# A change to a kernel

A Trainium2 kernel in raw Bass. Each change is traced through the code before it is run; then its result is given, and at the end why.

## The inputs

From the reference program:

~~~python
kernel_name = 'mk_seq_postln_d1_jaxref_r8_218c4b'
~~~

The reference program's inputs, by name, type and shape:

~~~text
L0_attn_x: float32 [16, 256, 128]
L0_attn_ln0_w: float32 [128]
L0_attn_ln0_b: float32 [128]
L0_attn_ln1_w: float32 [128]
L0_attn_ln1_b: float32 [128]
L0_attn_ln2_w: float32 [128]
L0_attn_ln2_b: float32 [128]
L0_attn_time_decay: float32 [128]
L0_attn_time_first: float32 [128]
L0_attn_tmk: float32 [128]
L0_attn_tmv: float32 [128]
L0_attn_tmr: float32 [128]
L0_attn_Wk: float32 [128, 128]
L0_attn_Wv: float32 [128, 128]
L0_attn_Wr: float32 [128, 128]
L0_attn_Wo: float32 [128, 128]
L0_attn_cmk: float32 [128]
L0_attn_cmr: float32 [128]
L0_attn_Wfk: float32 [512, 128]
L0_attn_Wfr: float32 [128, 128]
L0_attn_Wfv: float32 [128, 512]
L0_ffn_Ws1: float32 [128, 512]
L0_ffn_bs1: float32 [512]
L0_ffn_Ws2: float32 [256, 128]
L0_ffn_bs2: float32 [128]
L0_ffn_We1: float32 [12, 128, 768]
L0_ffn_be1: float32 [12, 768]
L0_ffn_We2: float32 [12, 384, 128]
L0_ffn_be2: float32 [12, 128]
L0_ffn_Wr: float32 [128, 12]
L0_ffn_br: float32 [12]
~~~

## The kernel

This version passes the check below. Parts that the changes do not touch are left out, as marked.

~~~python
import concourse.bass as bass
from concourse import mybir
from contextlib import ExitStack
def build(nc, x, out, vecs, rows, sqw, wfk, wfv, wrt, ws1, ws2, we1, we2, be1, be2, bs2):
    F32, BF16 = mybir.dt.float32, mybir.dt.bfloat16
    I32, U32 = mybir.dt.int32, mybir.dt.uint32
    ALU = mybir.AluOpType
    ACT = mybir.ActivationFunctionType
    AX = mybir.AxisListType
    ds = bass.ds
    B, T, C = x.shape
    P = 128
    N = B * T
    NT = N // P
    CT = 4
    CH = NT // CT
    W = CT * P
    SQ = W // T
    E = we1.shape[0]
    HR = we2.shape[1]
    HK = HR // P
    H1 = 2 * HR
    HF = wfk.shape[1] // P
    HS = ws2.shape[0] // P
# ... lines 25 to 37 left out
    BATCH = ((0, 2), (2, 4), (4, 6), (6, 8))
    BT = 2 * CT
    x_v = x.rearrange("b t c -> (b t) c").rearrange("(n p) c -> p n c", p=P)
    out_v = out.rearrange("b t c -> (b t) c").rearrange("(n p) c -> p n c", p=P)
# ... lines 42 to 47 left out
    ctx = ExitStack()
    with ctx:
        def sb(name, shape, dt=F32):
            return ctx.enter_context(nc.sbuf_tensor(name, shape, dt))
        def sem(name):
            return ctx.enter_context(nc.semaphore(name))
        rows_all = sb("rows_all", [P, NT, RW])
        x_all = rows_all[:, :, 0:C]
        x0_all = sb("x0_all", [P, NT, C])
        xnT_all = sb("xnT_all", [P, N])
        y_first = x0_all
        y_second = xnT_all[:, :].rearrange("p (n c) -> p n c", c=C)
        flat = x0_all[:, :, :].rearrange("p n c -> p (n c)")
        zero_row = x0_all[:, NT - 1, :]
        pad_cols = x0_all[:, NT - CT:NT - 1, :].rearrange("p n c -> p (n c)")[:, 0:PADS * (RW - C)].rearrange("p (i c) -> p i c", c=RW - C)
        we1_sb = sb("we1_sb", [P, E, H1])
        we2_sb = sb("we2_sb", [P, E, HK, C])
        BE2, BS2 = 0, E * C
# ... lines 66 to 76 left out
        NB = (E * C + C) // P
        braw = sb("braw", [P, NB])
        bleft = sb("bleft", [P, NB])
        bleft2 = sb("bleft2", [P, NB])
        bpart = [sb(f"bpart{n}", [P, NB], BF16) for n in range(3)]
        B2 = E * C // P
# ... lines 83 to 118 left out
        which = sb("which", [P, BT])
        fall = sb("fall", [P, BT])
        rel = sb("rel", [P, BT])
        total = sb("total", [P, BT])
        w_second = sb("w_second", [P, BT])
        slot = sb("slot", [P, K, BT])
        slot_i = sb("slot_i", [P, K, NT], U32)
        half = sb("half", [P, CT])
        eps4 = sb("eps4", [P, CT])
        minus4 = sb("minus4", [P, CT])
        wait_here = sb("wait_here", [1, 1])
        lg = sb("lg", [P, NT, E])
# ... lines 131 to 144 stand in the diff
        ab = tmp("ab", [P, 2, SQ, T + 1])
        gap = tmp("gap", [P, 2, W])
        below_p = tmp("below_p", [P, 2, W])
        below_m = tmp("below_m", [P, 2, W])
        e_plus = tmp("e_plus", [P, 2, W])
        e_minus = tmp("e_minus", [P, 2, W])
        old_in_state, new_in_output = e_plus[:, 0, :], e_plus[:, 1, :]
        new_in_state, old_in_output = e_minus[:, 0, :], e_minus[:, 1, :]
        e2v = tmp("e2v", [P, W])
        new_v = tmp("new_v", [P, W])
        nd = tmp("nd", [P, 2, W])
        th = tmp("th", [P, W])
        rec = tmp("rec", [P, W])
        yT = tmp("yT", [P, W])
        x1c = tmp("x1c", [P, CT, C])
        z2 = tmp("z2", [P, CT, C])
        h2T = tmp("h2T", [P, SQ, T + 1])
        h2k = tmp("h2k", [P, SQ, T])
        xk2 = tmp("xk2", [P, W])
        kf = tmp("kf", [P, HF, W])
        th2 = tmp("th2", [P, W])
        x2c = tmp("x2c", [P, W])
        s13 = tmp("s13", [P, CT, C])
        x3c = tmp("x3c", [P, CT, C])
        block_buffers.close()
        bias_rows = sb("bias_rows", [P, E * C + C], BF16)
# ... lines 171 to 193 left out
        other = [sb(f"other{b}", [P, U]) for b in range(DB)]
        moved = [sb(f"moved{b}", [P, U, 2]) for b in range(DB)]
        goes = [sb(f"goes{b}", [P, U, 2]) for b in range(DB)]
        goes_to = [sb(f"goes_to{b}", [P, U], U32) for b in range(DB)]
        gsh = sb("gsh", [P, HS, W])
        ash = sb("ash", [P, HS, W])
        xg = [flat[:, m * RW:(m + 1) * RW] for m in range(XB)]
        xT = [sb(f"xT{m}", [P, P]) for m in range(U)]
        gl = [sb(f"gl{b}", [P, HR]) for b in range(2)]
        UA = 3
# ... lines 204 to 216 stand in the diff
        s = {}
        for n in ("w_loaded mix_w_ready x_loaded consts pool_consts edges scaled "
                  "bn0 bn1 bn2 bn3 pow0 pow1 pow2 pow3 nmr0 nmr1 nmr2 nmr3 "
                  "z0_ready z0w_ready x0_ready z1_ready hT_psum hT_ready k_ready v_ready r_ready "
# ... lines 221 to 233 stand in the diff
            sp.dma_start(sq_sb[:, :, :], sqw.rearrange("s p c -> p s c")).then_inc(s["w_loaded"], 16)
            sp.dma_start(wfk_sb[:, :], wfk).then_inc(s["w_loaded"], 16)
            sp.dma_start(wfv_sb[:, :, :], wfv.rearrange("(j p) c -> p j c", p=P)).then_inc(s["w_loaded"], 16)
            sp.dma_start(wrt_sb[:, :], wrt).then_inc(s["w_loaded"], 16)
            with sp.Fori(1, CH) as c:
                sp.wait_ge(s["x_loaded"], c * 16)
                sp.dma_start(x_all[:, ds(c * CT, CT), :], x_v[:, ds(c * CT, CT), :]).then_inc(s["x_loaded"], 16)
            sp.wait_ge(s["pads_built"], 1)
            for to, lo, hi in ((pad_rows_v, 0, E), (unused_v, E, PADS)):
                sp.dma_start(to[:, :, 0:C], zero_row.unsqueeze(1).to_broadcast([P, hi - lo, C])).then_inc(s["pads_written"], 16)
                sp.dma_start(to[:, :, C:RW], pad_cols[:, lo:hi, :]).then_inc(s["pads_written"], 16)
            sp.dma_start(braw[:, 0:B2], be2.rearrange("e h -> (e h)").rearrange("(p a) -> p a", a=B2)).then_inc(s["bias_loaded"], 16)
            sp.dma_start(braw[:, B2:NB], bs2.rearrange("(p a) -> p a", a=NB - B2)).then_inc(s["bias_loaded"], 16)
            for to, of in ((be1_sb[:, :], be1),
                           (ws1_sb[:, :], ws1), (ws2_sb[:, :, :], ws2.rearrange("(j p) c -> p j c", p=P)),
                           (we1_sb[:, :, :], we1.rearrange("e d h -> d e h")),
                           (we2_sb[:, :, :, :], we2.rearrange("e (j p) c -> p e j c", p=P))):
                sp.dma_start(to, of).then_inc(s["expert_w_loaded"], 16)
        DEPTH = 8
        SENT = 33
        def pipeline(eng, turn):
            def run(i):
                def at(lag, step, *args):
                    if not isinstance(i, int) or 0 <= i - lag < CH:
                        step(i - lag, *args)
                turn(i, at)
            for i in range(CH + DEPTH):
# ... lines 261 to 264 left out
        def over(ap, n):
            return ap.unsqueeze(2).to_broadcast([P, ap.shape[1], n])
        def under(ap, n):
            return ap.unsqueeze(1).to_broadcast([P, n, ap.shape[1]])
        routed_ops = [0]
        def chosen(v, b):
            nv = nc.vector
            lo, hi = BATCH[b][0] * CT, BATCH[b][1] * CT
            m = hi - lo
            def routed_by(ins):
                routed_ops[0] += 1
                ins.then_inc(s["route"], 1)
                v.wait_ge(s["route"], routed_ops[0])
            for k, of in enumerate((lg[:, lo:hi, :], lg2[:, 0:m, :])):
                found = rows_all[:, lo:hi, CODE] if k == 0 else which[:, 0:m]
                routed_by(nv.tensor_reduce(top[k][:, 0:m], of, AX.X, ALU.max))
                routed_by(nv.tensor_tensor(eq[:, 0:m, :], of, over(top[k][:, 0:m], E), ALU.is_equal))
                routed_by(nv.tensor_tensor(eq[:, 0:m, :], eq[:, 0:m, :], under(keep_first[:, :], m), ALU.mult))
                routed_by(nv.tensor_reduce(found, eq[:, 0:m, :], AX.X, ALU.max))
                routed_by(nv.tensor_tensor(pick[k][:, 0:m, :], under(keep_first[:, :], m), over(found, E), ALU.is_equal))
                if k == 0:
                    routed_by(nv.scalar_tensor_tensor(lg2[:, 0:m, :], pick[0][:, 0:m, :], -1e30, of, ALU.mult, ALU.add))
            nv.tensor_tensor(fall[:, 0:m], top[1][:, 0:m], top[0][:, 0:m], ALU.subtract).then_inc(s["fall_ready"], 1)
            nv.tensor_tensor(sel[:, 0:m, :], pick[0][:, 0:m, :], pick[1][:, 0:m, :], ALU.add).then_inc(s["chosen"], 1)
        def placed(v, b, ps):
            nv = nc.vector
            lo, hi = BATCH[b][0] * CT, BATCH[b][1] * CT
            m = hi - lo
# ... lines 293 to 298 left out
            routed_by(nv.reciprocal(rows_all[:, lo:hi, W0], total[:, 0:m]))
            routed_by(nv.tensor_tensor(w_second[:, 0:m], rel[:, 0:m], rows_all[:, lo:hi, W0], ALU.mult))
            nv.tensor_tensor(rows_all[:, lo:hi, DW], w_second[:, 0:m], rows_all[:, lo:hi, W0], ALU.subtract)
# ... lines 302 to 310 left out
            nv.tensor_copy(slot_i[:, :, lo:hi], slot[:, :, 0:m]).then_inc(s["slots_ready"], 1)
        def fallen(a, b):
            m = (BATCH[b][1] - BATCH[b][0]) * CT
            a.wait_ge(s["fall_ready"], b + 1)
            nc.scalar.activation(rel[:, 0:m], fall[:, 0:m], ACT.Exp, scale=1.0 / TAU).then_inc(s["rel_ready"], 1)
        def prefixes(t, b, ps):
            nt = nc.tensor
            m = (BATCH[b][1] - BATCH[b][0]) * CT
# ... lines 319 to 323 left out
            for d in range(1, m + 1):
                last = add(d, ones_bf, 0, m + 1 - d, d == m)
            last.then_inc(s["prefix_ready"], 1)
        def scatter_rows(g, first, last):
            ng = nc.gpsimd
            for i in range(first, last):
                n, k = i // K, i % K
                for b, (lo, hi) in enumerate(BATCH):
                    if n == lo * CT and k == 0:
                        g.wait_ge(s["slots_ready"], b + 1)
# ... lines 334 to 341 stand in the diff
            nv.memset(h2T[:, :, 0:1], 0.0)
            nv.memset(pp[:, :, 0:1], NEG)
            nv.memset(ab[:, :, :, 0:1], 0.0)
            nv.memset(ones_bf[:, :], 1.0)
            nv.memset(ones_ex[:, :], 1.0)
            nv.memset(rows_all[:, :, C:RW], float(N))
            nv.memset(x0_all[:, NT - CT:NT, :], 0.0)
            nv.memset(ntl[:, E:EX], float(TILES))
            nv.memset(sel[:, BT:BT + 1, :], 0.0)
            nv.memset(eps4[:, :], EPS)
# ... lines 352 to 354 left out
            def prepare():
# ... lines 356 to 371 left out
                v.wait_ge(s["iotas"], 1)
# ... lines 373 to 385 left out
            def split_biases():
                v.wait_ge(s["bias_loaded"], 2 * 16)
# ... lines 388 to 393 left out
            def stats(n, tiles, c):
                bn = s["bn" + n]
                for t in range(CT):
                    last = nv.bn_stats(bst[n][:, t, :], tiles[:, t, :])
# ... lines 398 to 400 left out
                for t in range(CT):
                    last = nv.bn_aggr(mv[n][:, t, :], bst[n][:, t, :])
                last.then_inc(bn, 1)
            def stats0(c):
                after(v, "nmr0", c)
                v.wait_ge(s["x_loaded"], (c + 1) * 16)
                stats("0", x_all[:, ds(c * CT, CT), :], c)
            def stats1(c):
                after(v, "nmr1", c)
                v.wait_ge(s["x0_ready"], c + 1)
                stats("1", x0_all[:, ds(c * CT, CT), :], c)
# ... lines 412 to 485 left out
            def logits(c):
                v.wait_ge(s["logits_psum"], c + 1)
                nv.tensor_tensor(lg[:, ds(c * CT, CT), :], pT[:, 0:CT * E].rearrange("p (n e) -> p n e", e=E),
                                 br_sb.unsqueeze(1).to_broadcast([P, CT, E]), ALU.add).then_inc(s["logits_ready"], 1)
            def turn(i, at):
# ... lines 491 to 506 left out
                at(5, carried)
                at(4, maximum)
                if i == 12:
                    placed(v, 1, pT[:, PT_PREFIX])
                at(4, gaps)
                at(7, x3)
                at(7, stats3)
                at(6, mix)
                if i == 14:
                    placed(v, 2, pT[:, PT_PREFIX])
                at(5, one_over)
# ... lines 518 to 526 stand in the diff
            def apply(n, to, of):
                for t in range(CT):
                    last = na.activation(to[:, t, :], of[:, t, :], ACT.Identity,
                                         bias=nmr[n][:, t:t + 1], scale=rstd[n][:, t:t + 1])
                return last
            def norm0(c):
                a.wait_ge(s["nmr0"], c + 1)
                after(a, "z0w_ready", c)
                apply("0", z0, x_all[:, ds(c * CT, CT), :]).then_inc(s["z0_ready"], 1)
            def norm1(c):
                a.wait_ge(s["nmr1"], c + 1)
                after(a, "hT_psum", c)
                apply("1", z1, x0_all[:, ds(c * CT, CT), :]).then_inc(s["z1_ready"], 1)
# ... lines 540 to 543 left out
            def norm3(c):
                a.wait_ge(s["nmr3"], c + 1)
                a.wait_ge(s["s13_ready"], c + 1)
                apply("3", x_all[:, ds(c * CT, CT), :], x3c).then_inc(s["xn_ready"], 1)
            def affine1(c):
                a.wait_ge(s["hT_psum"], c + 1)
                after(a, "r_ready", c)
                na.activation(hT[:, :, 1:T + 1], pT[:, :].rearrange("p (q t) -> p q t", t=T), ACT.Identity,
                              bias=col(LN1B), scale=col(LN1W)).then_inc(s["hT_ready"], 1)
            def affine2(c):
# ... lines 554 to 556 left out
                na.activation(h2T[:, :, 1:T + 1], pT[:, :].rearrange("p (q t) -> p q t", t=T), ACT.Identity,
                              bias=col(LN2B), scale=col(LN2W)).then_inc(s["h2_ready"], 1)
            def affine2k(c):
                a.wait_ge(s["h2_psum"], c + 1)
                after(a, "mixed2", c)
                na.activation(h2k[:, :, :], pT[:, :].rearrange("p (q t) -> p q t", t=T), ACT.Identity,
                              bias=ln2b_cmk, scale=ln2w_cmk).then_inc(s["h2k_ready"], 1)
            def by_channel(c):
                a.wait_ge(s["xnT_psum"], c + 1)
                na.activation(xnT_all[:, ds(c * W, W)], pT[:, :], ACT.Copy).then_inc(s["xnT_ready"], 1)
            def below(c):
                a.wait_ge(s["delta_ready"], c + 1)
                after(a, "exp_ready", c)
                na.activation(below_p[:, :, :], gap[:, :, :], ACT.Relu, scale=-1.0)
                na.activation(below_m[:, :, :], gap[:, :, :], ACT.Relu).then_inc(s["gaps_ready"], 1)
            def factors(c):
                a.wait_ge(s["gaps_ready"], c + 1)
                after(a, "den_ready", c)
                na.activation(e_plus[:, :, :], below_p[:, :, :], ACT.Exp, scale=-1.0)
                na.activation(e_minus[:, :, :], below_m[:, :, :], ACT.Exp, scale=-1.0).then_inc(s["exp_ready"], 1)
            def x1(c):
# ... lines 578 to 580 left out
                na.activation(x1c[:, :, :], po[:, :].rearrange("p (n c) -> p n c", c=C), ACT.Copy).then_inc(s["x1_ready"], 1)
            def gate(c):
                a.wait_ge(s["r_ready"], c + 1)
                after(a, "y_half", c)
                na.activation(th[:, :], pr[:, :], ACT.Tanh, scale=0.5).then_inc(s["th_ready"], 1)
            def gate2(c):
                a.wait_ge(s["r2_ready"], c + 1)
                after(a, "x2_step", c)
                na.activation(th2[:, :], pr[:, :], ACT.Tanh, scale=0.5).then_inc(s["th2_ready"], 1)
            def relu(c, j):
# ... lines 591 to 593 left out
                na.activation(kf[:, j, :], pf[j % 2][:, :], ACT.Relu).then_inc(s["relu_done"], 1)
            def square(c, j):
                a.wait_ge(s["relu_done"], c * HF + j + 1)
                na.activation(kf[:, j, :], kf[:, j, :], ACT.Square).then_inc(s["sq_act"], 1)
# ... lines 598 to 620 left out
                at(3, norm1)
                at(6, affine2)
                at(6, affine2k)
                at(4, below)
                at(6, gate2)
            pipeline(a, turn)
        def over_deviation(g, ve, nm, rs, nmr_, mv_, step, c, ready):
            ng = nc.gpsimd
            ng.tensor_tensor(ve[:, :], mv_[:, :, 1], eps4[:, :], ALU.add)
            ng.tensor_tensor(nm[:, :], mv_[:, :, 0], minus4[:, :], ALU.mult).then_inc(step, 1)
            g.wait_ge(step, c * 2 + 1)
# ... lines 632 to 639 stand in the diff
            ng.affine_select(out=ident[:, :], in_=ident[:, :], compare_op=ALU.not_equal, fill=1.0,
                             base=0, pattern=[[-1, P]], channel_multiplier=1).then_inc(s["pool_consts"], 1)
            g.wait_ge(s["edges"], 1)
            ng.affine_select(out=upper[:, :], in_=ones_bf[:, :], compare_op=ALU.is_gt, fill=0.0,
                             base=0, pattern=[[1, P]], channel_multiplier=-1)
            ng.iota(lane_i[:, :], pattern=[[1, P]], base=0, channel_multiplier=0)
            ng.iota(part_i[:, :], pattern=[[1, 1]], base=0, channel_multiplier=1)
            ng.iota(token_i[:, :], pattern=[[W, CH], [1, CT]], base=0, channel_multiplier=CT)
            ng.iota(pad_i[:, :], pattern=[[P, PADS]], base=SLOTS, channel_multiplier=1)
            ng.iota(base_i[:, :], pattern=[[REGION, E]], base=0, channel_multiplier=0)
            ng.iota(keep_i[:, :], pattern=[[-1, E]], base=E, channel_multiplier=0).then_inc(s["iotas"], 1)
            def deviation(c, n):
                g.wait_ge(s["bn" + n], c * 2 + 2)
                after(g, ("z0_ready", "z1_ready", "z2_ready", "xn_ready")[int(n)], c)
                over_deviation(g, veps[n], negm[n], rstd[n], nmr[n], mv[n], s["pow" + n], c, s["nmr" + n])
            def weigh0(c):
# ... lines 656 to 659 left out
                ng.tensor_tensor(z0w[:, :, :], z0[:, :, :], ln0w.unsqueeze(1).to_broadcast([P, CT, C]),
                                 ALU.mult).then_inc(s["z0w_ready"], 1)
            def shift0(c):
                g.wait_ge(s["z0w_ready"], c + 1)
                if c == CH - 1:
                    g.wait_ge(s["pads_written"], 4 * 16)
                ng.tensor_tensor(x0_all[:, ds(c * CT, CT), :], z0w[:, :, :],
                                 ln0b.unsqueeze(1).to_broadcast([P, CT, C]), ALU.add).then_inc(s["x0_ready"], 1)
            def add_new(c):
                g.wait_ge(s["nd_ready"], c + 1)
                ng.tensor_tensor(nd[:, 0, :], nd[:, 0, :], new_v[:, :], ALU.add)
                ng.tensor_tensor(nd[:, 1, :], nd[:, 1, :], new_in_output, ALU.add).then_inc(s["den_ready"], 1)
            def residual(c):
                g.wait_ge(s["x1_ready"], c + 1)
                after(g, "x3_ready", c)
                ng.tensor_tensor(s13[:, :, :], x1c[:, :, :], x_all[:, ds(c * CT, CT), :], ALU.add).then_inc(s["s13_ready"], 1)
            def turn(i, at):
# ... lines 677 to 684 left out
                at(2, deviation, "1")
                at(5, deviation, "2")
# ... lines 687 to 711 left out
                at(6, deviation, "3")
                at(5, residual)
                if i == 10:
                    scatter_rows(g, 5, 9)
                if i == 11:
                    scatter_rows(g, 15, 16)
                if i == 12:
                    scatter_rows(g, 21, 25)
                if i == 13:
                    scatter_rows(g, 30, 31)
                at(0, deviation, "0")
# ... lines 723 to 730 stand in the diff
            t.wait_ge(s["pool_consts"], 2)
            t.wait_ge(s["edges"], 1)
            def turned(of):
                for n in range(CT):
                    last = nt.transpose(pT[:, n * P:(n + 1) * P], of[:, n, :], ident[:, :])
                return last
            readers = {"pT": None, "pr": None}
            def take_bank(bank, reader, count):
                if readers[bank]:
                    t.wait_ge(s[readers[bank][0]], readers[bank][1])
# ... lines 741 to 769 left out
            def router(c):
                t.wait_ge(s["xnT_ready"], c + 1)
                take_bank("pT", "logits_ready", c + 1)
# ... lines 773 to 775 left out
                last.then_inc(s["logits_psum"], 1)
# ... lines 777 to 801 left out
            def rwkv(c):
# ... lines 803 to 805 left out
                for n in range(CT):
                    to = po[:, n * P:(n + 1) * P]
                    nt.matmul(to, ident[:, :], x0_all[:, ds(c * CT + n, 1), :].rearrange("p a c -> p (a c)"), start=True, stop=False)
                    last = nt.matmul(to, yT[:, n * P:(n + 1) * P], sq_sb[:, 3, :], start=False, stop=True)
                last.then_inc(s["po_ready"], 1)
            def turn(i, at):
# ... lines 812 to 820 left out
                at(6, turn3)
                at(4, rwkv)
                at(6, router)
                at(5, hidden, 3)
                at(2, turn1)
                if i == 8:
                    prefix(0)
                if i == 12:
                    prefix(2)
                if i == 10:
# ... lines 831 to 837 stand in the diff
                  "fin_sum fin_ready fin_pow fin_nmr fin_out").split():
            s2[n] = sem("e_" + n)
        x_loaded2 = [sem(f"x_loaded2_{m}") for m in range(XB)]
# ... lines 841 to 847 stand in the diff
        sh_ps = banks[0:2 * HS]
# ... lines 849 to 862 stand in the diff
            for n in range(E):
                to = sp.value_load(pad_at[0:1, n:n + 1], min_val=0, max_val=E * REGION - P)
                sp.dma_start(dispatch[ds(to, P), :], pad_rows[n * P:(n + 1) * P, :]).then_inc(s2["pads_placed"], 16)
            sp.wait_ge(s2["tiles_known"], 1)
            sp.wait_ge(s["dispatched"], SLOTS // P * 16)
            sp.wait_ge(s2["pads_placed"], E * 16)
            def load_rows(n):
                at = sp.value_load(word[0:1, n:n + 1])
                row = sp.snap((at >> 4) * P).with_bounds(min_val=0, max_val=E * REGION + (UNUSED - 1) * P)
                if n >= XB:
                    sp.wait_ge(s2["goes_ready"], (n - XB) // U + 1)
                    sp.wait_ge(s2["xT_psum"], n - XB + 1)
                sp.dma_start(xg[n % XB], dispatch[ds(row, P), :]).then_inc(x_loaded2[n % XB], 16)
            def load_weights(n):
                at = sp.value_load(word[0:1, n:n + 1])
                e = sp.snap(at & 15).with_bounds(min_val=0, max_val=E - 1)
                if n >= U:
                    sp.wait_ge(s2["up_ready"], (n - U + 1) * HK)
                sp.dma_start(w1[n % U][:, :], we1_sb[:, ds(e, 1), :].rearrange("p a h -> p (a h)")).then_inc(w1_loaded[n % U], 16)
            for n in range(U):
                load_rows(n)
            for n in range(TILES):
                load_weights(n)
                if n + U < TILES:
                    load_rows(n + U)
            for m in range(YO):
                sp.wait_ge(scattered[m], len(range(m, TILES, YO)) * 16)
            sp.wait_ge(s2["sh_added"], CH)
            for c in range(CH):
# ... lines 892 to 911 stand in the diff
                at = slice(c * CT, (c + 1) * CT)
                g.wait_ge(s2["sh_taken"], c + 1)
                ng.tensor_tensor(x_all[:, at, :], x_all[:, at, :], shared_out[:, at, :], ALU.add).then_inc(s2["sh_added"], 1)
            for n in range(TILES):
# ... lines 916 to 929 stand in the diff
                done[0] += 1
                ins.then_inc(s2["tiles_step"], 1)
                v.wait_ge(s2["tiles_step"], done[0])
            def shared_act(c):
                for j in range(HS):
                    v.wait_ge(s2["sh_up"], c * HS + j + 1)
                    v.wait_ge(s2["sh_gelu"], c * HS + j + 1)
                    if j == 0:
                        after2(v, "sh_out", c)
                    nv.scalar_tensor_tensor(ash[:, j, :], sh_ps[j][:, :], col(BS1 + j), gsh[:, j, :], ALU.add,
                                            ALU.mult).then_inc(s2["sh_act"], 1)
            def find_tiles():
                tiled_by(nv.tensor_copy(pad_at[:, :], run[0:1, :]))
                v.wait_ge(s2["tiles_step"], done[0])
                tiled_by(nv.tensor_scalar(run_i[:, :], run[:, :], float(P - 1), None, ALU.add))
                nv.memset(wait_here[:, :], 0.0).then_inc(s2["rows_known"], 1)
# ... lines 946 to 957 left out
            def tell_tiles():
# ... lines 959 to 963 left out
                nv.scalar_tensor_tensor(word[:, :], lane_f[0:1, 0:TILES], 16.0, ps_tot[0:1, 0:TILES], ALU.mult,
                                        ALU.add).then_inc(s2["tiles_known"], 1)
                tiled_by(nv.tensor_copy(owner[:, 1:TILES + 1], ps_tot[0:1, P:P + TILES]))
                for lo, hi, at in ((0, U, 0), (U, SPAN, U)):
                    last = nv.tensor_tensor(owner_at[:, :, lo:hi], owner[:, at:at + TILES].rearrange("o (g m) -> o g m", m=U)[:, :, 0:hi - lo],
                                            places[:, lo:hi].unsqueeze(1).to_broadcast([1, GROUPS, hi - lo]), ALU.mult)
# ... lines 970 to 980 left out
            for c in range(2, CH):
# ... lines 982 to 997 left out
            def act_of(n):
                for j in range(HK):
# ... lines 1000 to 1002 left out
                    after2(v, "y_ready", n - UA + 1)
                    nv.scalar_tensor_tensor(actT[n % UA][:, at], ps_a[j][:, 0:P], tile_bias[:, j, n:n + 1], gl[n % 2][:, at],
                                            ALU.add, ALU.mult).then_inc(s2["act_ready"], 1)
            def give_y(n):
                after2(v, scattered[n % YO], n // YO * 16)
                v.wait_ge(s2["goes_ready"], n // U + 1)
                v.wait_ge(s2["y_ready"], n + 1)
                nv.tensor_scalar(yo[n % YO][:, :], ps_y[:, 0:C], goes[n // U % DB][:, n % U, 1:2], None, ALU.mult).then_inc(s2["yo_ready"], 1)
            v.wait_ge(s2["bias_ready"], 1)
            where_to(0)
            for n in range(TILES):
                act_of(n)
                if n > 0:
                    give_y(n - 1)
                if n % U == 2 and n + U < TILES:
# ... lines 1018 to 1036 stand in the diff
                    a.wait_ge(s2["sh_gate"], c * HS + j + 1)
                    after2(a, "sh_act", c * HS - HS + j + 1)
                    na.activation(gsh[:, j, :], sh_ps[HS + j][:, :], ACT.Gelu, bias=col(BS1 + HS + j)).then_inc(s2["sh_gelu"], 1)
            def shared_take(c):
                a.wait_ge(s2["sh_out"], c + 1)
                na.activation(shared_out[:, c * CT:(c + 1) * CT, :], sh_y[:, :].rearrange("p (n c) -> p n c", c=C), ACT.Copy).then_inc(s2["sh_taken"], 1)
            fallen(a, LAST_B)
            shared_gelu(0)
            for c in range(1, CH):
                shared_gelu(c)
                shared_take(c - 1)
                if c == 2:
                    a.wait_ge(s2["bias_psum"], 1)
                    na.activation(tile_bias[:, :, :].rearrange("p j n -> p (j n)"), ps_pre[:, 0:H1 // P * TILES],
                                  ACT.Copy).then_inc(s2["bias_ready"], 1)
            shared_take(CH - 1)
            a.wait_ge(s2["bias_ready"], 1)
            def take_x(n):
                a.wait_ge(s2["xT_psum"], n + 1)
                after2(a, "up_ready", (n - U + 1) * HK)
                na.activation(xT[n % U][:, :], ps_x[:, 0:P], ACT.Copy).then_inc(s2["xT_ready"], 1)
            def gelu_of(n):
                for j in range(HK):
                    a.wait_ge(s2["gate_ready"], n * HK + j + 1)
                    after2(a, "act_ready", (n - 2) * HK + j + 1)
                    na.activation(gl[n % 2][:, j * P:(j + 1) * P], ps_g[j][:, 0:P], ACT.Gelu,
                                  bias=tile_bias[:, HK + j, n:n + 1]).then_inc(s2["gelu_ready"], 1)
            take_x(0)
            take_x(1)
            for n in range(TILES):
                gelu_of(n)
# ... lines 1068 to 1082 stand in the diff
                return nt.matmul(to, ones_bf[:, :], bias_rows[:, ds(row, width)], start=False, stop=True)
            def shared_in(c):
                for half_, name, free in ((HS, "sh_gate", "sh_gelu"), (0, "sh_up", "sh_act")):
                    for j in range(HS):
                        after2(t, free, c * HS - HS + j + 1)
                        nt.matmul(sh_ps[half_ + j][:, :], ws1_sb[:, (half_ + j) * P:(half_ + j + 1) * P],
                                  xnT_all[:, c * W:(c + 1) * W], start=True, stop=True).then_inc(s2[name], 1)
            def shared_back(c):
                t.wait_ge(s2["sh_act"], (c + 1) * HS)
                after2(t, "sh_taken", c)
                for n in range(CT):
                    for j in range(HS):
                        nt.matmul(sh_y[:, n * P:(n + 1) * P], ash[:, j, n * P:(n + 1) * P], ws2_sb[:, j, :],
                                  start=j == 0, stop=False)
                    last = biased(sh_y[:, n * P:(n + 1) * P], BS2, C)
# ... lines 1098 to 1108 left out
            def turn_x(n):
                t.wait_ge(x_loaded2[n % XB], (n // XB + 1) * 16)
                after2(t, "xT_ready", n)
                nt.transpose(ps_x[:, 0:P], xg[n % XB][:, 0:C], ident[:, :]).then_inc(s2["xT_psum"], 1)
            def experts_of(r):
                word = t.value_load(packed[0:1, ds(r, 1)])
# ... lines 1115 to 1117 left out
            def gate_of(m, n, uses):
                t.wait_ge(s2["xT_ready"], n + 1)
                t.wait_ge(w1_loaded[m], (uses + 1) * 16)
                for j in range(HK):
                    after2(t, "gelu_ready", n * HK - HK + j + 1)
                    hidden(ps_g[j], m, HR + j * P).then_inc(s2["gate_ready"], 1)
            def up_of(m, n):
                for j in range(HK):
                    after2(t, "act_ready", n * HK - HK + j + 1)
                    hidden(ps_a[j], m, j * P).then_inc(s2["up_ready"], 1)
            def second(m, n, e):
                t.wait_ge(s2["act_ready"], n * HK + HK)
                after2(t, "yo_ready", n)
                for j in range(HK):
# ... lines 1132 to 1137 stand in the diff
            for c in range(1, CH):
                shared_in(c)
                shared_back(c - 1)
                if c == 1:
                    tell_tiles()
            shared_back(CH - 1)
            t.wait_ge(s2["code_psum"], 1)
            t.wait_ge(s2["owner_ready"], 1)
            turn_x(0)
            turn_x(1)
            t.wait_ge(s2["sh_gelu"], CH * HS)
            t.wait_ge(s2["bias_ready"], 1)
            t.wait_ge(s2["rows_moved"], 3 * 16)
            for n in range(TILES):
# ... lines 1152 to 1156 left out
                if n == 0:
                    t.wait_ge(s2["sh_taken"], CH)
# ... lines 1159 to 1163 left out
            def add_to(c, of, first=False, last=False):
                return nt.matmul(banks[c][:, :], ident[:, :], of[:, c * CT:(c + 1) * CT, :], start=first, stop=last)
            t.wait_ge(s2["sh_added"], CH)
            t.wait_ge(s2["gelu_ready"], TILES * HK)
            t.wait_ge(s2["act_ready"], TILES * HK)
            t.wait_ge(s2["xT_ready"], TILES)
            for c in (0, 1, 2, 3, 5, 6, 7):
                add_to(c, x_all, first=True)
            t.wait_ge(s2["yo_ready"], TILES)
            add_to(4, x_all, first=True)
            for c in range(CH):
# ... lines 1175 to 1180 stand in the diff
    from concourse.bass_utils import run_bass_kernel_spmd
    a = {k.removeprefix("L0_"): np.asarray(v) for k, v in inputs.items()}
    columns = [a[f"attn_{n}"] for n in ("ln1_w", "ln1_b", "ln2_w", "ln2_b", "time_decay", "time_first",
                                        "tmk", "tmv", "tmr", "cmk", "cmr")]
    columns += list(a["ffn_bs1"].reshape(-1, 128))
    arrays = {
        "x": a["attn_x"],
        "vecs": np.stack(columns, axis=1),
        "rows": np.concatenate([a["attn_ln0_w"], a["attn_ln0_b"], a["ffn_br"]]),
        "sqw": np.stack([a[f"attn_{n}"].T for n in ("Wk", "Wv", "Wr", "Wo", "Wfr")]),
        "wfk": a["attn_Wfk"].T,
# ... lines 1192 to 1207 left out
~~~

## The check

Each version is built for the chip and then run in the instruction-level simulator with its race detector on. The run must end, and the outputs must be finite and agree with the reference within bounds. A version can fail by a data race, a semaphore race, a deadlock, NaN or inf, wrong values, a read of memory that it has not written, or a refusal by the build. The simulator fills memory that was never written with NaN and refuses most reads of bytes that still belong to an earlier tile.

## Change 1, to the kernel above

~~~diff
--- before.py
+++ after.py
@@ -131,14 +131,14 @@
         block_buffers = ExitStack()
         def tmp(name, shape, dt=F32):
             return block_buffers.enter_context(nc.sbuf_tensor(name, shape, dt))
+        z0 = tmp("z0", [P, CT, C])
+        z0w = tmp("z0w", [P, CT, C])
         bst = {n: tmp(f"bst{n}", [P, CT, 6]) for n in "0123"}
         mv = {n: tmp(f"mv{n}", [P, CT, 2]) for n in "0123"}
         veps = {n: tmp(f"veps{n}", [P, CT]) for n in "0123"}
         negm = {n: tmp(f"negm{n}", [P, CT]) for n in "0123"}
         rstd = {n: tmp(f"rstd{n}", [P, CT]) for n in "0123"}
         nmr = {n: tmp(f"nmr{n}", [P, CT]) for n in "0123"}
-        z0 = tmp("z0", [P, CT, C])
-        z0w = tmp("z0w", [P, CT, C])
         z1 = tmp("z1", [P, CT, C])
         hT = tmp("hT", [P, SQ, T + 1])
         pp = tmp("pp", [P, SQ, T + 1])
@@ -204,13 +204,13 @@
         actT = [sb(f"actT{m}", [P, HR]) for m in range(UA)]
         yo = [sb(f"yo{m}", [P, C]) for m in range(YO)]
         w1 = [sb(f"w1_{m}", [P, H1]) for m in range(U)]
-        fo = [ash[:, m, :].rearrange("p (n c) -> p n c", c=C) for m in range(2)]
-        fst = [sb(f"fst{m}", [P, CT, 6]) for m in range(2)]
-        fmv = [sb(f"fmv{m}", [P, CT, 2]) for m in range(2)]
-        fve = [sb(f"fve{m}", [P, CT]) for m in range(2)]
-        fne = [sb(f"fne{m}", [P, CT]) for m in range(2)]
-        frs = [sb(f"frs{m}", [P, CT]) for m in range(2)]
-        fnm = [sb(f"fnm{m}", [P, CT]) for m in range(2)]
+        fo = [x0_all[:, c * CT:(c + 1) * CT, :] for c in range(CH)]
+        fst = [sb(f"fst{c}", [P, CT, 6]) for c in range(CH)]
+        fmv = [sb(f"fmv{c}", [P, CT, 2]) for c in range(CH)]
+        fve = [sb(f"fve{c}", [P, CT]) for c in range(CH)]
+        fne = [sb(f"fne{c}", [P, CT]) for c in range(CH)]
+        frs = [sb(f"frs{c}", [P, CT]) for c in range(CH)]
+        fnm = [sb(f"fnm{c}", [P, CT]) for c in range(CH)]
         banks = [ctx.enter_context(nc.psum_tensor(f"bank{i}", [P, 512], F32)) for i in range(8)]
         pk, pv, pr, pT, pf0, pf1, pkv, po = banks
         pf = (pf0, pf1)
@@ -221,13 +221,10 @@
                   "pp_ready delta_ready gaps_ready exp_ready ev_ready states_ready rec_ready s13_ready y_half nd_ready den_ready th_ready yT_ready "
                   "po_ready x1_ready z2_ready h2_psum h2_ready h2k_ready mixed2 fk_ready relu_done split "
                   "sq_act r2_ready th2_ready kv_ready x2_step x3_ready xn_ready xnT_psum xnT_ready "
-                  "logits_psum logits_ready expert_w_loaded bias_loaded iotas "
+                  "logits_psum logits_ready rows_zero expert_w_loaded bias_loaded iotas "
                   "pads_built pads_written route chosen fall_ready rel_ready prefix_ready slots_ready dispatched").split():
             s[n] = sem(n)
-        first_block = ExitStack()
-        block = first_block.enter_context(nc.Block())
-        @block.sync
-        def _(sp):
+        def attention_sync(sp):
             sp.dma_start(x_all[:, 0:CT, :], x_v[:, 0:CT, :]).then_inc(s["x_loaded"], 16)
             sp.dma_start(rows_sb[:, :], rows.partition_broadcast(P)).then_inc(s["w_loaded"], 16)
             sp.dma_start(v_sb[:, :], vecs).then_inc(s["w_loaded"], 16)
@@ -334,8 +331,7 @@
                 ng.indirect_dma_start(dispatch, bass.IndirectOffsetOnAxis(ap=slot_i[:, k, n:n + 1], axis=0), rows_all[:, n, :],
                                       None).then_inc(s["dispatched"], 16)
         PT_PREFIX = slice(64, 64 + (BT + 1) * E)
-        @block.vector
-        def _(v):
+        def attention_vector(v):
             nv = nc.vector
             nv = nc.vector
             nv.memset(hT[:, :, 0:1], 0.0)
@@ -518,9 +514,10 @@
                 at(5, output)
                 if i == 12:
                     split_biases()
+                if i == 13:
+                    nv.memset(bias_rows[:, :], 0.0).then_inc(s["rows_zero"], 1)
             pipeline(v, turn)
-        @block.scalar
-        def _(a):
+        def attention_scalar(a):
             na = nc.scalar
             a.wait_ge(s["w_loaded"], 6 * 16)
             na.activation(dec[:, 5:6], col(DECAY), ACT.Exp).then_inc(s["consts"], 1)
@@ -632,8 +629,7 @@
             ng.tensor_tensor(rs[:, :], ve[:, :], half[:, :], ALU.pow).then_inc(step, 1)
             g.wait_ge(step, c * 2 + 2)
             ng.tensor_tensor(nmr_[:, :], nm[:, :], rs[:, :], ALU.mult).then_inc(ready, 1)
-        @block.gpsimd
-        def _(g):
+        def attention_gpsimd(g):
             ng = nc.gpsimd
             ng.memset(ident[:, :], 0.0).then_inc(s["pool_consts"], 1)
             g.wait_ge(s["pool_consts"], 1)
@@ -723,8 +719,7 @@
                 if i == 9:
                     scatter_rows(g, 2, 3)
             pipeline(g, turn)
-        @block.tensor
-        def _(t):
+        def attention_tensor(t):
             nt = nc.tensor
             t.wait_ge(s["w_loaded"], 6 * 16)
             t.wait_ge(s["mix_w_ready"], 1)
@@ -831,7 +826,7 @@
                     prefix(1)
             pipeline(t, turn)
         s2 = {}
-        for n in ("rows_zero rows_moved shared_rows_moved rows_known pads_placed tiles_known tiles_step "
+        for n in ("rows_moved shared_rows_moved rows_known pads_placed tiles_known tiles_step "
                   "word_psum code_psum code_ready bias_psum bias_ready owner_ready goes_step goes_ready "
                   "sh_gate sh_up sh_gelu sh_act sh_out sh_taken sh_added "
                   "xT_psum xT_ready gate_ready up_ready gelu_ready act_ready y_ready yo_ready "
@@ -841,7 +836,7 @@
         scattered = [sem(f"scattered{m}") for m in range(YO)]
         w1_loaded = [sem(f"w1_loaded{m}") for m in range(U)]
         y_loaded = [sem(f"y_loaded{m}") for m in range(CH)]
-        stored = [sem(f"stored{m}") for m in range(2)]
+        stored = sem("stored")
         LAST_B = len(BATCH) - 1
         ps_g, ps_a = banks[0:HK], [banks[3], banks[5], banks[6]]
         ps_y, ps_x = banks[4], banks[7]
@@ -849,14 +844,10 @@
         sh_y, ps_code, ps_pre, ps_tot = banks[4], banks[5], banks[6], banks[7]
         shared_out = xnT_all[:, :].rearrange("p (n c) -> p n c", c=C)
         fin = [banks[c][:, :].rearrange("p (n c) -> p n c", c=C) for c in range(CH)]
-        first_block.close()
-        experts = ctx.enter_context(nc.Block())
-        @experts.sync
-        def _(sp):
-            sp.wait_ge(s2["rows_zero"], 1)
+        def experts_sync(sp):
+            sp.wait_ge(s["rows_zero"], 1)
             sp.wait_ge(s["split"], 5)
-            for lo, hi, base, zeroed, name in ((B2, NB, BS2, 1, "shared_rows_moved"), (0, B2, BE2, 2, "rows_moved")):
-                sp.wait_ge(s2["rows_zero"], zeroed)
+            for lo, hi, base, name in ((B2, NB, BS2, "shared_rows_moved"), (0, B2, BE2, "rows_moved")):
                 for n in range(3):
                     sp.dma_start(bias_rows[n:n + 1, base:base + (hi - lo) * P], bpart[n][:, lo:hi]).then_inc(s2[name], 16)
             sp.wait_ge(s2["rows_known"], 1)
@@ -892,20 +883,15 @@
                 at = slice(c * CT, (c + 1) * CT)
                 sp.dma_start(y_first[:, at, :], routed_v[:, 0, c:c + 1, :, :].rearrange("p n t c -> p (n t) c")).then_inc(y_loaded[c], 16)
                 sp.dma_start(y_second[:, at, :], routed_v[:, 1, c:c + 1, :, :].rearrange("p n t c -> p (n t) c")).then_inc(y_loaded[c], 16)
-            with sp.Fori(0, CH // 2) as r:
-                for b in range(2):
-                    sp.wait_ge(s2["fin_out"], r * 2 + b + 1)
-                    sp.dma_start(out_v[:, ds((r * 2 + b) * CT, CT), :], fo[b][:, :, :]).then_inc(stored[b], 16)
-            for b in range(2):
-                sp.wait_ge(stored[b], CH // 2 * 16)
+            for c in range(CH):
+                sp.wait_ge(s2["fin_out"], c + 1)
+                sp.dma_start(out_v[:, c * CT:(c + 1) * CT, :], fo[c][:, :, :]).then_inc(stored, 16)
+            sp.wait_ge(stored, CH * 16)
         def after2(eng, name, count):
             if not (isinstance(count, int) and count <= 0):
                 eng.wait_ge(name if not isinstance(name, str) else s2[name], count)
-        @experts.gpsimd
-        def _(g):
+        def experts_gpsimd(g):
             ng = nc.gpsimd
-            ng.memset(bias_rows[:, BS2:BS2 + C], 0.0).then_inc(s2["rows_zero"], 1)
-            ng.memset(bias_rows[:, 0:BS2], 0.0).then_inc(s2["rows_zero"], 1)
             scatter_rows(g, SENT, SLOTS // P)
             g.wait_ge(s["dispatched"], SLOTS // P * 16)
             for c in range(CH):
@@ -916,14 +902,10 @@
                 g.wait_ge(s2["yo_ready"], n + 1)
                 ng.indirect_dma_start(routed, bass.IndirectOffsetOnAxis(ap=goes_to[n // U % DB][:, n % U:n % U + 1], axis=0), yo[n % YO][:, :],
                                       None).then_inc(scattered[n % YO], 16)
-            def deviation(c, b):
+            for c in range(CH):
                 g.wait_ge(s2["fin_ready"], c * 2 + 2)
-                after2(g, "fin_out", c - 1)
-                over_deviation(g, fve[b], fne[b], frs[b], fnm[b], fmv[b], s2["fin_pow"], c, s2["fin_nmr"])
-            for c in range(CH):
-                deviation(c, c % 2)
-        @experts.vector
-        def _(v):
+                over_deviation(g, fve[c], fne[c], frs[c], fnm[c], fmv[c], s2["fin_pow"], c, s2["fin_nmr"])
+        def experts_vector(v):
             nv = nc.vector
             done = [0]
             def tiled_by(ins):
@@ -1018,19 +1000,16 @@
                     where_to(n // U + 1)
             give_y(TILES - 1)
             for c in range(CH):
-                b = c % 2
                 v.wait_ge(s2["fin_sum"], c + 1)
-                after2(v, "fin_out", c - 1)
                 for t in range(CT):
-                    last = nv.bn_stats(fst[b][:, t, :], fin[c][:, t, :])
+                    last = nv.bn_stats(fst[c][:, t, :], fin[c][:, t, :])
                 last.then_inc(s2["fin_ready"], 1)
                 v.wait_ge(s2["fin_ready"], c * 2 + 1)
                 nv.memset(wait_here[:, :], 0.0)
                 for t in range(CT):
-                    last = nv.bn_aggr(fmv[b][:, t, :], fst[b][:, t, :])
+                    last = nv.bn_aggr(fmv[c][:, t, :], fst[c][:, t, :])
                 last.then_inc(s2["fin_ready"], 1)
-        @experts.scalar
-        def _(a):
+        def experts_scalar(a):
             na = nc.scalar
             def shared_gelu(c):
                 for j in range(HS):
@@ -1068,15 +1047,12 @@
                 if n + 2 < TILES:
                     take_x(n + 2)
             for c in range(CH):
-                b = c % 2
                 a.wait_ge(s2["fin_nmr"], c + 1)
-                after2(a, stored[b], c // 2 * 16)
                 for t in range(CT):
-                    last = na.activation(fo[b][:, t, :], fin[c][:, t, :], ACT.Identity,
-                                         bias=fnm[b][:, t:t + 1], scale=frs[b][:, t:t + 1])
+                    last = na.activation(fo[c][:, t, :], fin[c][:, t, :], ACT.Identity,
+                                         bias=fnm[c][:, t:t + 1], scale=frs[c][:, t:t + 1])
                 last.then_inc(s2["fin_out"], 1)
-        @experts.tensor
-        def _(t):
+        def experts_tensor(t):
             nt = nc.tensor
             t.wait_ge(s["expert_w_loaded"], 5 * 16)
             def biased(to, row, width):
@@ -1132,6 +1108,7 @@
                     nt.matmul(ps_y[:, 0:C], actT[m][:, j * P:(j + 1) * P],
                               we2_sb[:, ds(e, 1), j, :].rearrange("p a c -> p (a c)"), start=j == 0, stop=False)
                 biased(ps_y[:, 0:C], BE2 + e * C, C).then_inc(s2["y_ready"], 1)
+            t.wait_ge(s["logits_ready"], CH)
             shared_in(0)
             prefixes(t, LAST_B, ps_tot[:, PT_PREFIX])
             t.wait_ge(s2["shared_rows_moved"], 3 * 16)
@@ -1175,6 +1152,27 @@
                 t.wait_ge(y_loaded[c], 2 * 16)
                 add_to(c, y_first)
                 add_to(c, y_second, last=True).then_inc(s2["fin_sum"], 1)
+        block = ctx.enter_context(nc.Block())
+        @block.sync
+        def _(sp):
+            attention_sync(sp)
+            experts_sync(sp)
+        @block.gpsimd
+        def _(g):
+            attention_gpsimd(g)
+            experts_gpsimd(g)
+        @block.vector
+        def _(v):
+            attention_vector(v)
+            experts_vector(v)
+        @block.scalar
+        def _(a):
+            attention_scalar(a)
+            experts_scalar(a)
+        @block.tensor
+        def _(t):
+            attention_tensor(t)
+            experts_tensor(t)
 def kernel(**inputs):
     import numpy as np
     import concourse.bacc as bacc
~~~

### Trace

1. The hunks in order.
- `z0`, `z0w` move to the head of the `tmp` group; `bst`, `mv`, `veps`, `negm`, `rstd` and `nmr` shift up.
- `fo` becomes eight slices of `x0_all`; `fst`…`fnm` become eight copies each.
- `rows_zero` moves from `s2` to `s`; both Blocks' bodies become plain functions.
- Vector gains `nv.memset(bias_rows[:, :], 0.0)` at i == 13; two GpSimd memsets go.
- `stored` becomes one semaphore, and the output loop is unrolled.
- The `first_block.close()` boundary goes.
- The final loops on GpSimd, Vector and Scalar drop their `fin_out` and `stored` waits.
- Tensor gains `t.wait_ge(s["logits_ready"], CH)`.
- One Block runs attention and then experts on each engine.

2. Sizes. `BATCH` ends at 8, so CH = 8, NT = 32, W = 512, and C = 128 since a 512-column bank is viewed as (CT, C). The pipeline runs i = 0..15. `z0` and `z0w` take 2048 bytes each per partition. `bias_rows` takes (E+1)*256 bytes. With E <= 15 it fits within those 4096 bytes.

3. Is the early memset of `bias_rows` ordered after the other engines' use of `z0` and `z0w`? Scalar writes `z0` and increments `z0_ready`. GpSimd reads `z0` in weigh0, incrementing `z0w_ready`; shift0 waits on that, reads `z0w` and increments `x0_ready`. For c = 7, Vector's stats1 does `v.wait_ge(s["x0_ready"], 8)`. `at(4, maximum)` for chunk 7 is at i = 11 and depends on that normalisation, so x0_ready = 8 was seen before i = 13. The memset has its order.

4. Readers of `bias_rows`. Sync waits `rows_zero` >= 1, then `split` >= 5, then writes rows 0..2 by DMA. The one memset covers both old column ranges, so one increment suffices for both loop passes. Tensor's `biased` in the shared path follows `shared_rows_moved` 48, and the expert path follows `rows_moved` 48. Rows 3..127 are zeros from the memset and are ordered through the same chain.

5. The main question: every buffer allocated after `block_buffers.close()` lies over attention temporaries, and no barrier separates them now. What does logits_ready = 8 imply? Backwards for chunk 7: logits on Vector <- router <- `xnT_ready` <- turn3 <- `xn_ready` (norm3) <- `nmr3` <- x3. x3 needs x2c, th2, kf, h2T, h2k, x1c, po and yT, and those need th, nd, the e factors, gap, pp, hT and z1. SQ = W // T puts whole sequences inside a chunk, so no printed last-chunk product is left unconsumed. Each engine's earlier work stands before its chunk-7 work in its queue.

6. Each engine's first expert writes. Tensor waits `logits_ready` 8 before shared_in(0). Scalar begins with `fallen(a, LAST_B)`, waiting `fall_ready` 4; `gsh` waits for `sh_gate`, which comes after Tensor's new wait. Vector has itself executed logits(7). GpSimd scatters from persistent `rows_all`. Sync writes `w1` and `xg` only after `tiles_known`, produced from Tensor and Vector expert work. All stand after the attention chain.

7. PSUM. shared_in(0) writes banks 0..3 if HS = 2, including bank 3 = `pT`. Could `placed(v, 2, pT[:, PT_PREFIX])`, at i == 14, still be reading it? prefix(2) is issued at Tensor i = 12, while `at(6, turn3)` for chunk 7 is at i = 13 and transposes over all 512 columns of `pT`. Vector's x3(7), on which that transpose depends, is `at(7, x3)` at i = 14, ahead of placed(2) there. turn3(7) needs placed(2)'s bank read finished, or the prefix values would be overwritten in the passing kernel as well; the `take_bank` arguments for that are left out. Since logits(7) follows turn3(7), logits_ready = 8 also covers the read. Banks 4..7 (`pf0`, `pf1`, `pkv`, `po`) have their last reads in kf, x3 and x1, none after x3(7). No bank collision appears.

8. State shared over batches: `sel`, `fall`, `rel`. chosen(3) overwrites `sel`; prefix(2)'s reads complete before `prefix_ready`, which placed(2) consumes on Vector first. `fall` is read by Scalar before `rel_ready`, also consumed by placed(2). fallen(3) writes `rel` only after `fall_ready` 4, behind placed(2) on Vector. The call site of chosen(3) is left out, but Vector order suffices wherever it stands after i = 14.

9. Data loaded by attention Sync without the barrier. The `pad_rows` copy needs `pads_written` 64; shift0(7) waits for that value and leads through logits to `rows_known`, which Sync awaits. `we1_sb` is read by Sync's `load_weights`; Tensor waits `expert_w_loaded` 80 before the work leading to `tiles_known`. Both chains use full DMA counts, as the Trainium skill's DMA page requires.

10. Now `fo[c]`, which is the same memory as `y_first` chunk c. Tensor reads it in `add_to(c, y_first)`, followed by the y_second matmul that increments `fin_sum`. The Trainium skill's TensorE page has matmuls complete in program order. Vector waits fin_sum c+1, GpSimd waits fin_ready 2c+2, Scalar waits fin_nmr c+1, then overwrites chunk c. A load for another chunk uses another slice. Chunk 0, 4 and 7 behave alike. The `xg` reads of that memory precede the y loads.

11. Final counters. c = 0: Vector raises fin_ready to 1 then 2; GpSimd uses fin_pow 1 and 2 and raises fin_nmr to 1. c = 7: fin_ready 16, fin_pow 16, fin_nmr 8, fin_out 8. Separate `fst`…`fnm` make the dropped `fin_out` waits unnecessary. The `bn_stats` to `bn_aggr` wait remains. The eight output DMAs share `stored`, but the only wait is for the total, 128, so no partial count is trusted. No later write touches `fo`.

12. Deadlock and names. Attention depends on no expert instruction, so the new `logits_ready` wait is reached and met. The functions run late; no printed build-scope rebinding changes a name they capture. `after2`, `s2` and `fin` exist before the Block runs. Each (fst, fmv, fve, fne, frs, fnm) set holds 192 bytes of data, so growth is at least 6*192 = 1152 bytes; the total cannot be formed, and the allocation before may be bounded by the temporaries. The bf16 memset to SBUF is an ordinary Vector operation.

13. Weighing. No certain fault was found. The riskiest new access is the expert phase's reuse of temporaries and banks without a barrier; it is closed by `t.wait_ge(s["logits_ready"], CH)` with `v.wait_ge(s["logits_psum"], c + 1)`. The early memset closes by `x0_ready`. Residual risk lies in left-out expert lines that may write an overlay early. The forecast is that it passes.

Verdict before the run: it passes the check (chance of passing: 83 in 100).

### Result

The version failed with a data race.

~~~text
RaceCondition: Single-core race (core 0)
READ(lg) without proper synchronization with prior op WRITE(lg) which is DVE instruction #557, but this READ is only synchronized with DVE instructions through #556.
Prior Instruction I-4024 : DVE TensorTensor wait:S[logits_psum]>=8 out=[dt.float32@lg_set+336:[[384, 128], [1, 48]]] in=[dt.float32@bank3_set:[[512, 128], [1, 48]], dt.float32@rows_sb_set+256:[[268, 128], [0, 4], [1, 12]]] op=AluOpType.add  update:S[logits_ready]++1
Current Instruction I-4025 : DVE TensorReduce out=[dt.float32@top0_set:[[8, 128], [1, 8]]] in=[dt.float32@lg_set+288:[[384, 128], [12, 8], [1, 12]]] op=AluOpType.max axis=AxisListType.X  update:S[route]++1
~~~

## Trying a fix

I-4024 (#557) is logits(7): it waits logits_psum 8, writes lg from float offset 336 (tile 28 * 12) and increments logits_ready. I-4025 is the first reduction of chosen(3), reading lg from 288 (tile 24 * 12) over eight tiles. Both are on Vector, and the read is synchronized only through #556. Queue order does not make the written data visible, and the logits_psum wait precedes the write. Closing `first_block` had separated them; calling `experts_vector(v)` straight after `attention_vector(v)` removed that. Only Tensor gained `t.wait_ge(s["logits_ready"], CH)`. The call of chosen(3) is unprinted, likely at the start of the expert work. Vector itself must wait for logits_ready 8. Placing this between the two calls covers every first expert access there, not only that of chosen.

~~~diff
--- before.py
+++ after.py
@@ -1165,4 +1165,5 @@
         def _(v):
             attention_vector(v)
+            v.wait_ge(s["logits_ready"], CH)
             experts_vector(v)
         @block.scalar
~~~

The wait counts logits(7) itself, so all of lg is complete before chosen(3) reads it. Eight logits calls give exactly CH increments, all issued before the wait and with no later ones, so it can neither deadlock nor be fed by a stray increment. No memory is added. The other engines enter through cross-engine waits behind that chain. The remaining risk is a second hazard in left-out expert lines that the removed boundary also guarded; the printed accesses show none. Chance of passing: 80 in 100.

The patched version passed the check.

The run confirms that the wait on Vector's own last `logits_ready` increment cures the fault; it was not run on a chip. It gives up no part of the change. The start of `chosen` is another place. That `chosen(3)` stands in the expert work was a guess at left-out lines; the run bears it out, since a wait between the two calls could not have come before a call of `chosen(3)` inside `attention_vector`. The forecast's "The other engines enter through cross-engine waits behind that chain" is false for Sync: it starts after `rows_zero` and `split`, neither of which waits for the last logits. It is false for GpSimd too: `scatter_rows(g, SENT, SLOTS // P)` starts with tiles of the third batch, before the wait for `slots_ready` 4.

## Why change 1 failed

The rule comes from the Trainium skill's VectorE page: program order on Vector does not make one instruction's result visible to the next; a semaphore wait does. `chosen` opens with no wait, and `routed_by` waits only after the instruction that it wraps. Before the change, the boundary between the two Blocks stood between the pair. The call is not printed, but the wait that cured the race lies where that boundary was.

The hazard class exists on trn2, where the page measured stale reads. Whether this pair reads stale is not run: the reduce passes 48 older elements first.

The trace in hindsight. Step 8 went wrong: "The call site of chosen(3) is left out, but Vector order suffices wherever it stands after i = 14." It checked `sel`, `fall` and `rel` and did not ask who wrote `lg`. Step 6 made the same assumption with "Vector has itself executed logits(7)". Queue order was taken for completion. Step 6's "All stand after the attention chain" is also false for GpSimd, whose first expert scatters wait for nothing behind the last logits.

Printed code showed otherwise: `chosen` reads `lg[:, lo:hi, :]` with no wait before it, and `logits` only increments. `fallen(a, LAST_B)` and `prefixes(t, LAST_B, ...)` in the expert functions pointed to the last batch being routed across the removed boundary.

Step 7 was not closed from the printed lines. It put `x3` for chunk 7 ahead of `placed(v, 2, ...)`, so that dependency does not show the bank read finished, and it leaned on the passing kernel. The patched version passed, so no run shows a fault there.

To carry over. When a Block boundary is removed, list same-engine pairs that straddled it as well as cross-engine ones: a Vector instruction that reads what an earlier Vector instruction wrote then needs a wait that covers that write's completion or an explicit drain.
